# A change to a kernel

A Trainium2 kernel in raw Bass. Each change is traced through the code before it is run; then its result is given, and at the end why.

## The inputs

From the reference program:

~~~python
kernel_name = 'mk_adaln_d1_jaxref_r8_2d99ca'
_drawn_inputs = setup_inputs
def setup_inputs(seed: int=0):
    np.random.seed(seed)
    _w = jnp.asarray
    def _L0_attn_setup():
        import jax, jax.numpy as jnp
        import numpy as np
        B, S, D = (2, 256, 128)
        H = 16
        DK = 128
        DV = 128
        EPS = 1e-05
        key = jax.random.key(seed)
        k1, k2, k3, k4 = jax.random.split(key, 4)
        x = jax.random.normal(k1, (B, S, D), dtype=jnp.float32)
        Wq = jax.random.normal(k2, (DK, D), dtype=jnp.float32) * 0.02
        Wk = jax.random.normal(k3, (DK, D), dtype=jnp.float32) * 0.02
        Wv = jax.random.normal(k4, (DV, D), dtype=jnp.float32) * 0.02
        return {'x': x, 'Wq': Wq, 'Wk': Wk, 'Wv': Wv}
    _L0_attn_in = _L0_attn_setup()
    def _L0_ffn_setup():
        import jax, jax.numpy as jnp
        import numpy as np
        B, S, D, H, E, K = (2, 256, 128, 256, 8, 2)
        key = jax.random.key(seed)
        ks = jax.random.split(key, 8)
        s_in = 1.0 / np.sqrt(D)
        s_hid = 1.0 / np.sqrt(H)
        return {'x': jax.random.normal(ks[0], (B, S, D), dtype=jnp.float32), 'w1': jax.random.normal(ks[1], (E, D, H), dtype=jnp.float32) * s_in, 'b1': jax.random.normal(ks[2], (E, H), dtype=jnp.float32) * 0.01, 'w2': jax.random.normal(ks[3], (E, D, H), dtype=jnp.float32) * s_in, 'b2': jax.random.normal(ks[4], (E, H), dtype=jnp.float32) * 0.01, 'w3': jax.random.normal(ks[5], (E, H, D), dtype=jnp.float32) * s_hid, 'b3': jax.random.normal(ks[6], (E, D), dtype=jnp.float32) * 0.01, 'gate_w': jax.random.normal(ks[7], (D, E), dtype=jnp.float32) * s_in}
    _L0_ffn_in = _L0_ffn_setup()
    _L0_c = _w((lambda *s: np.random.randn(*s).astype(np.float32) * 0.05)(16, 128))
    _L0_wmod = _w((lambda *s: np.random.randn(*s).astype(np.float32) * 0.05)(128, 6 * 128) * 128 ** (-0.5))
    _d = {'L0_attn_x': _L0_attn_in['x'], 'L0_attn_Wq': _L0_attn_in['Wq'], 'L0_attn_Wk': _L0_attn_in['Wk'], 'L0_attn_Wv': _L0_attn_in['Wv'], 'L0_ffn_w1': _L0_ffn_in['w1'], 'L0_ffn_b1': _L0_ffn_in['b1'], 'L0_ffn_w2': _L0_ffn_in['w2'], 'L0_ffn_b2': _L0_ffn_in['b2'], 'L0_ffn_w3': _L0_ffn_in['w3'], 'L0_ffn_b3': _L0_ffn_in['b3'], 'L0_ffn_gate_w': _L0_ffn_in['gate_w'], 'L0_c': _L0_c, 'L0_wmod': _L0_wmod}
    _x0 = _d['L0_attn_x']
    _d['L0_attn_x'] = jax.random.normal(jax.random.fold_in(jax.random.key(seed), 1), (16, 512, 128), dtype=_x0.dtype)
    del _x0
    return _d
def setup_inputs(seed=0):
    import zlib
    import numpy as np
    out = dict(_drawn_inputs(seed))
    spreads = {}
    factors = {'L0_attn_Wq': 8.0,
     'L0_attn_Wk': 8.0,
     'L0_attn_Wv': 8.0,
     'L0_ffn_b1': 50.381,
     'L0_ffn_b2': 53.035,
     'L0_ffn_b3': 30.673}
    for name, (base, spread) in spreads.items():
        noise = np.random.default_rng([zlib.crc32(name.encode()), seed]).standard_normal(out[name].shape)
        drawn = base * np.exp(spread * noise) if base else spread * noise
        out[name] = jnp.asarray(drawn.astype(out[name].dtype))
    for name, factor in factors.items():
        out[name] = (out[name] * factor).astype(out[name].dtype)
    return out
~~~

## The kernel

This version passes the check below. Parts that the changes do not touch are left out, as marked.

~~~python
from contextlib import ExitStack
import numpy as np
import concourse.bass as bass
from concourse import mybir
F32 = mybir.dt.float32
BF16 = mybir.dt.bfloat16
F32R = mybir.dt.float32r
U32 = mybir.dt.uint32
I32 = mybir.dt.int32
ALU = mybir.AluOpType
ACT = mybir.ActivationFunctionType
AX_X = mybir.AxisListType.X
P = 128
NB, S, D = 16, 512, 128
HEADS, DK = 16, 8
G = D // DK
TOK = S // HEADS
PARTS = 3
Q_SLOTS = ((0, 3, 0), (3, 2, 1), (5, 1, 2))
K_SLOTS = (0, 3), (3, 2), (5, 1)
ROWS = 6 * DK
HALF = 64
N8 = HEADS // 2
QUADS = 16
STEPS = 4 * QUADS
LAG = 13
LOADS = 2 * len(Q_SLOTS)
MOVES = 2
PAIR = 2 * TOK
MCOLS = 32
BUFS = 3
TT = S // P
E, HID = 8, 256
HC = HID // P
EPS = 1e-5
GROUPS = ((0, 12), (12, 16))
BLK = 512
BT = BLK // P
BLOCKS = [((last - first) * S * 2 + E * (BLK - 1)) // BLK for first, last in GROUPS]
CAPS = [(last - first) * S + BLK for first, last in GROUPS]
BASES = [sum(E * cap for cap in CAPS[:g]) for g in range(len(GROUPS))]
SPARE = sum(E * cap for cap in CAPS)
WIDE = D + 2
AT_W, AT_TOKEN = D, D + 1
IDLE_TOKEN = 2 * NB * S
IDLE = 16
IDLE_STEP = 2 * 2 * TT
RING = 7
Y_RING = 4
W3B = HC * D + 2 * HC
TWO_ONES = 0x3F803F80
DMA = 16
def misc_uses(b):
    uses = [
        (0, "x_turn", b + 1, 0), (1, "max_rows", b - 1, 1), (2, "q", b + 1, 0), (3, "k", b + 1, 0),
        (4, "v", b + 1, 0), (5, "h_turn", b - 3, 0), (7, "logits", b - 3, 0), (8, "mean", b - 2, 0),
        (9, "max_rows", b, 0), (10, "var", b - 2, 0), (12, "pos", b - 3, 0), (15, "z_turn", b - 2, 0),
    ]
    if b == NB:
        uses = sorted(uses + [(3, "count", 0, 0)])
    return [u for u in uses if 0 <= u[2] < NB]
def misc_table():
    order = [("x_turn", 0, 0), ("q", 0, 0), ("k", 0, 0), ("v", 0, 0)]
    for b in range(NB + 1):
        order += [u[1:] for u in misc_uses(b)]
    order += [
        ("h_turn", 14, 0), ("logits", 14, 0), ("mean", 15, 0), ("pos", 14, 0), ("var", 15, 0), ("z_turn", 15, 0),
        ("h_turn", 15, 0), ("logits", 15, 0), ("pos", 15, 0), ("count", 1, 0),
    ]
    return {u: n for n, u in enumerate(order)}
MISC = misc_table()
def misc_index(what, b, g=0):
    return MISC[(what, b, g)]
def group_of(f):
    return 0 if f < GROUPS[0][1] else 1
def head(group, h):
    return h % 2, 2 * group + h // 2
def build(nc, x, wqT, wkT, wvT, w1, b1T, w2, b2T, w3, b3, gate_w, cT, wmod, out):
    ctx = ExitStack()
    with ctx:
        def sb(name, shape, dt=F32):
            return ctx.enter_context(nc.sbuf_tensor(name, shape, dt))
        def sem(name):
            return ctx.enter_context(nc.semaphore(name))
        def dram(name, shape, dt=F32):
            return nc.dram_tensor(name, shape, dt, kind="Internal").ap()
# ... lines 87 to 102 left out
        before = sb("before", [P, P])
# ... lines 104 to 117 left out
        mod = sb("mod", [P, 6, NB])
# ... lines 119 to 125 left out
        x_in = sb("x_in", [P, TT, D])
        x_stats = sb("x_stats", [P, TT, 6])
        x_mv = sb("x_mv", [P, TT, 2])
        x_ve = sb("x_ve", [P, TT])
        x_rstd = sb("x_rstd", [P, TT])
        x_shift = sb("x_shift", [P, TT])
        x_norm = sb("x_norm", [P, TT, D])
# ... lines 133 to 143 left out
        max_rows = sb("max_rows", [PARTS * MCOLS, P], BF16)
# ... lines 145 to 155 left out
        y_mean = sb("y_mean", [P, 1])
# ... lines 157 to 160 left out
        y_rstd = sb("y_rstd", [P, 1])
        y_scale = sb("y_scale", [P, 1])
# ... lines 163 to 175 left out
        logits = sb("logits", [P, TT, E])
# ... lines 177 to 207 left out
        with ExitStack() as attention:
            for i in range(BUFS):
                Qt.append(attention.enter_context(nc.sbuf_tensor(f"Qt{i}", [P, N8, S], BF16)))
                Kt.append(attention.enter_context(nc.sbuf_tensor(f"Kt{i}", [P, N8, S], BF16)))
# ... lines 212 to 232 left out
        bank = [ctx.enter_context(nc.psum_tensor(f"bank{i}", [P, S], F32)) for i in range(8)]
# ... lines 234 to 260 left out
        s_misc_full = sem("s_misc_full")
        s_misc_read = sem("s_misc_read")
        s_x_in = sem("s_x_in")
        s_x_stats = sem("s_x_stats")
        s_x_mv = sem("s_x_mv")
        s_x_ve = sem("s_x_ve")
        s_x_rstd = sem("s_x_rstd")
        s_x_shift = sem("s_x_shift")
        s_x_norm = sem("s_x_norm")
# ... lines 270 to 275 left out
        s_q_landed = sem("s_q_landed")
        s_k_landed = sem("s_k_landed")
        s_v_relaid = sem("s_v_relaid")
        s_v_loaded = sem("s_v_loaded")
# ... lines 280 to 300 left out
        s_y_rstd = sem("s_y_rstd")
        s_y_scale = sem("s_y_scale")
        s_y_shift = sem("s_y_shift")
        s_z = sem("s_z")
# ... lines 305 to 354 left out
        def over_stages(eng, stage):
            for b in range(NB + 1):
                stage(b, b % 2)
        def b_is(b, n):
            return isinstance(b, int) and b == n
        def has(b, first, last):
            return not isinstance(b, int) or first <= b <= last
        def later(b, n=1):
            return not isinstance(b, int) or b >= n
        N_CONST = 17
        TABLE = 15
        N_BLOCKS = sum(BLOCKS)
        def block_at_n(n):
            g = 0 if n < BLOCKS[0] else 1
            return g, n - sum(BLOCKS[:g])
        def scattered(eng, n):
            eng.wait_ge(s_y_scattered[n % Y_RING], (n // Y_RING + 1) * BT * DMA)
        def wait_apart(eng, semaphore, value):
            eng.wait_ge(semaphore, value)
        def split(eng, src, rest, parts, done, k):
            eng.tensor_copy(parts[:, 0], src).then_inc(done[0], 1)
            eng.wait_ge(done[0], k + 1)
            eng.tensor_tensor(rest, src, parts[:, 0], ALU.subtract).then_inc(done[1], 1)
            wait_apart(eng, done[1], k + 1)
            eng.tensor_copy(parts[:, 1], rest).then_inc(done[2], 1)
            eng.wait_ge(done[2], k + 1)
            eng.tensor_tensor(parts[:, 2], rest, parts[:, 1], ALU.subtract).then_inc(done[3], 1)
        def set_ones(eng, buf, done):
            for first in (32, HALF + 32):
# ... lines 384 to 386 left out
        def _(sp):
# ... lines 388 to 390 left out
            ):
                sp.dma_start(dst, src).then_inc(s_w, DMA)
            def x_load(b):
                if later(b):
                    wait_apart(sp, s_x_norm, TT * b)
                sp.dma_start(x_in[:], x[b].rearrange("(t p) c -> p t c", p=P)).then_inc(s_x_in, DMA)
            def front_store(b, what):
                if what == "x_turn":
                    wait_apart(sp, s_misc_read, misc_index("x_turn", b) + 1)
                    sp.dma_start(h_dram[b], hT[:]).then_inc(s_h_stored, DMA)
                if what == "q":
                    sp.wait_ge(s_split_q[3], b + 1)
                    for i in range(PARTS):
                        sp.dma_start(q_dram[i].rearrange("d n g s -> g d n s"),
                                     q_parts[:, i].rearrange("c (n s) -> c n s", s=TOK)).then_inc(s_q_stored, DMA)
                if what == "k":
                    sp.wait_ge(s_split_k[3], b + 1)
                    for i in range(PARTS):
                        sp.dma_start(k_dram[i].rearrange("d n g s -> g d n s"),
                                     k_parts[:, i].rearrange("c (n s) -> c n s", s=TOK)).then_inc(s_k_stored, DMA)
                if what == "v":
                    sp.wait_ge(s_misc_read, misc_index("v", b) + 1)
                    sp.dma_start(v_dram.rearrange("(t p) c -> p t c", p=P), v_f[:]).then_inc(s_v_stored, DMA)
            def q_load(b):
                buf = b % BUFS
                if b >= BUFS:
                    sp.wait_ge(s_b, (b - BUFS + 1) * STEPS)
                elif b:
                    sp.wait_ge(s_w_rest, 2)
                sp.wait_ge(s_q_stored, (b + 1) * PARTS * DMA)
                for a in range(2):
                    for slot, count, part in Q_SLOTS:
                        row = HALF * a + DK * slot
                        sp.dma_start(Qt[buf][row:row + DK * count].rearrange("r n q -> r (n q)"),
                                     q_dram[part:part + 1, :, N8 * a:N8 * a + N8]
                                     .rearrange("i d n g s -> i d (n g s)")
                                     .broadcast_to([count, DK, N8 * S])).then_inc(s_q_landed, DMA)
            def k_load(b):
                buf = b % BUFS
                if b >= BUFS:
                    sp.wait_ge(s_b, (b - BUFS + 1) * STEPS)
                elif b == 0:
                    sp.wait_ge(s_clear, 3)
                else:
                    sp.wait_ge(s_clear_odd, 2 * b)
                    sp.wait_ge(s_b3_stored, DMA)
                sp.wait_ge(s_k_stored, (b + 1) * PARTS * DMA)
                for a in range(2):
                    for slot, count in K_SLOTS:
                        row = HALF * a + DK * slot
                        sp.dma_start(Kt[buf][row:row + DK * count].rearrange("r n q -> r (n q)"),
                                     k_dram[0:count, :, N8 * a:N8 * a + N8]
                                     .rearrange("j d n g s -> (j d) (n g s)")).then_inc(s_k_landed, DMA)
            def v_load(b):
                if later(b):
                    wait_apart(sp, s_v_relaid, b)
                sp.wait_ge(s_v_stored, (b + 1) * DMA)
                for g in range(4):
                    sp.dma_start(
                        v_land[32 * g:32 * g + TOK].rearrange("p (n i) d -> p n (i d)", n=HEADS),
                        v_dram.rearrange("(n p) (g w) -> g p n w", p=TOK, g=4)[g]).then_inc(s_v_loaded, DMA)
            def back_load(b, par):
                if later(b):
                    sp.wait_ge(s_y, b)
                wait_apart(sp, s_h_stored, (b + 1) * DMA)
                sp.dma_start(h_back[:], h_dram[b]).then_inc(s_back, DMA)
                for i in range(2):
                    sp.wait_ge(s_o_stored[i], (b + 1) * 2 * DMA)
                for a in range(2):
                    for i in range(2):
                        row = 32 * (a + 2 * i)
                        sp.dma_start(den[HALF * a:HALF * a + HALF, TOK * i:TOK * i + TOK],
                                     o_dram[par, row + DK].rearrange("j (g s) -> j g s", s=TOK))\
                            .then_inc(s_den, DMA)
                for a in range(2):
                    for i in range(2):
                        row = 32 * (a + 2 * i)
                        sp.dma_start(num[:, 2 * a + i],
                                     o_dram[par, row:row + DK].rearrange("d j (g s) -> g d j s", s=TOK))\
                            .then_inc(s_back, DMA)
            def inv_store(b, par):
                sp.wait_ge(s_inv, b + 1)
                sp.dma_start(inv_dram[par].rearrange("g (k x) -> k g x", x=PAIR), inv[:]).then_inc(s_inv_stored, DMA)
            def inv_load(b, par):
                sp.wait_ge(s_inv_stored, (b + 1) * DMA)
                sp.dma_start(den_inv[:], inv_dram[par].rearrange("(g o) s -> g o s", o=1).broadcast_to([G, DK, S]))\
                   .then_inc(s_back, DMA)
            def x_back_load(b):
                if later(b):
                    wait_apart(sp, s_misc_read, misc_index("z_turn", b - 1) + 1)
                sp.dma_start(x_back[:], x[b].rearrange("(t p) c -> p t c", p=P)).then_inc(s_x_back, DMA)
            def x2_store(b):
                wait_apart(sp, s_misc_read, misc_index("z_turn", b) + 1)
                sp.dma_start(x2_dram[b].rearrange("(t p) c -> p t c", p=P), x2_out[:]).then_inc(s_x2_stored, DMA)
            def mod_load(f):
                if f >= 2:
                    sp.wait_ge(s_h_row, 2 * (f - 1))
                elif f == 0:
                    sp.wait_ge(s_mod_stored, DMA)
                sp.dma_start(mod_all[:, f % 2].rearrange("p j c -> p (j c)"), mod_dram[f:f + 1]
                             .broadcast_to([P, 3 * D])).then_inc(s_mod_all[f % 2], DMA)
            def idle_fill(k):
                sp.wait_ge(s_idle_row, k + 2)
                first = SPARE + IDLE_STEP * P * k
                sp.dma_start(rows_dram[first:first + IDLE_STEP * P].rearrange("(p j) c -> p (j c)", p=P),
                             rows[:].rearrange("p f k t c -> p (f k t c)")).then_inc(s_idle_filled, DMA)
            def idle_store(g):
                sp.wait_ge(s_table, TABLE * (g + 1))
                for e in range(E):
                    at = sp.value_load(idle_at[g][0:1, e:e + 1], min_val=0, max_val=SPARE)
                    idle = SPARE + e * BLK
                    sp.dma_start(rows_dram[bass.ds(at, BLK)], rows_dram[idle:idle + BLK]).then_inc(s_idle, DMA)
            def group_ready(g):
                for par in range(2):
                    count = sum(1 for f in range(GROUPS[g][1]) if f % 2 == par)
                    sp.wait_ge(s_scattered[par], 2 * TT * count * DMA)
                sp.wait_ge(s_idle, E * (g + 1) * DMA)
            def row_load(n):
# ... lines 509 to 531 left out
                sp.dma_start(y2_in[:, b % 2].rearrange("p t k c -> p t (k c)"),
                             y2_dram[2 * S * b:2 * S * (b + 1)].rearrange("(t p k) c -> p t (k c)", p=P, k=2))\
                    .then_inc(s_y2_in[b % 2], DMA)
            def f_store(b):
                sp.wait_ge(s_fin, b + 1)
                sp.dma_start(out[b].rearrange("(t p) c -> p t c", p=P), y_out[:, b % 2]).then_inc(s_out[b % 2], DMA)
            def stage(b, par):
                if has(b, 0, NB - 3):
                    x_load(b + 2)
                if has(b, 2, NB + 1):
                    x_back_load(b - 2)
                if has(b, 3, NB + 2):
                    x2_store(b - 3)
                    mod_load(b - 3)
                if has(b, 0, NB - 2):
                    front_store(b + 1, "x_turn")
                if b in (1, 2):
                    idle_fill(2 * b - 2)
                if has(b, 2, NB + 1):
                    inv_store(b - 2, par)
                    inv_load(b - 2, par)
                if b == NB:
                    idle_store(0)
                if has(b, 0, NB - 2):
                    front_store(b + 1, "q")
                    front_store(b + 1, "v")
                    q_load(b + 1)
                    front_store(b + 1, "k")
                    v_load(b + 1)
                    k_load(b + 1)
                if has(b, 1, NB):
                    back_load(b - 1, 1 - par)
                if b in (1, 2):
                    idle_fill(2 * b - 1)
            x_load(0)
            for dst, src in ((w_raw[0], w1), (w_raw[1], w2)):
                sp.dma_start(dst, src.rearrange("e i h -> i e h")).then_inc(s_expert_w, DMA)
            for c in range(HC):
                sp.dma_start(w3b_all[:, :, c * D:(c + 1) * D], w3[:, c * P:(c + 1) * P].rearrange("e p d -> p e d"))\
                    .then_inc(s_expert_w, DMA)
# ... lines 572 to 614 left out
        def _(pool):
# ... lines 616 to 644 left out
            pool.affine_select(out=first_e[:], in_=first_e[:], compare_op=ALU.is_ge, fill=0.0, base=0,
                               pattern=[[1, E], [-1, E]], channel_multiplier=0).then_inc(s_first_e, 1)
            def split_q(b):
                wait_apart(pool, s_misc_read, misc_index("q", b) + 1)
                if later(b):
                    wait_apart(pool, s_q_stored, b * PARTS * DMA)
                split(pool, q_f[:], q_rest[:], q_parts, s_split_q, b)
            def split_k(b):
                wait_apart(pool, s_misc_read, misc_index("k", b) + 1)
                if later(b):
                    wait_apart(pool, s_k_stored, b * PARTS * DMA)
                split(pool, k_f[:], k_rest[:], k_parts, s_split_k, b)
            def split_max(b, side):
                n = 2 * b + side
                pool.wait_ge(s_max, (n + 1) * STEPS // 2)
                if n:
                    pool.wait_ge(s_misc_full, misc_index("max_rows", (n - 1) // 2, (n - 1) % 2) + 1)
                split(pool, neg_max[:, side], max_rest[:], max_parts[:].rearrange("p a i n -> p i a n"), s_split_max, n)
            def relay_v(b, par):
                wait_apart(pool, s_v_loaded, (b + 1) * 4 * DMA)
                if later(b, 2):
                    wait_apart(pool, s_pv, (b - 1) * QUADS)
                pool.tensor_copy(Vt[:, par, :, 0:DK], v_land[:]).then_inc(s_v_relaid, 1)
            def x_power(b):
                pool.wait_ge(s_x_ve, b + 1)
                pool.tensor_tensor(x_rstd[:], x_ve[:], neg_half[:], ALU.pow).then_inc(s_x_rstd, 1)
            def y_power(b):
                pool.wait_ge(s_misc_read, misc_index("var", b) + 1)
                pool.tensor_tensor(y_rstd[:], y_ve[:], neg_half[:, 0:1], ALU.pow).then_inc(s_y_rstd, 1)
            def add_h(b):
                pool.wait_ge(s_back, (b + 1) * 6 * DMA)
                for a in range(2):
                    half = slice(S // 2 * a, S // 2 * (a + 1))
                    pool.tensor_tensor(attn[:, half].rearrange("p (j i s) -> p j i s", j=4, i=2),
                                       num[:, 2 * a:2 * a + 2].rearrange("p i (j s) -> p j i s", s=TOK),
                                       den_inv[:, half].rearrange("p (j i s) -> p j i s", j=4, i=2), ALU.mult)\
                        .then_inc(s_attn, 1)
                pool.wait_ge(s_attn, 2 * (b + 1))
                if later(b):
                    pool.wait_ge(s_z, b)
                pool.tensor_tensor(y[:], attn[:], h_back[:], ALU.add).then_inc(s_y, 1)
            def front_power(f):
                pool.wait_ge(s_f_ve, f + 1)
                pool.tensor_tensor(f_rstd[:], f_ve[:], neg_half[:], ALU.pow).then_inc(s_f_rstd, 1)
            def front_rows(f):
                par = f % 2
                front_power(f)
                pool.wait_ge(s_f_rstd, f + 1)
                pool.tensor_tensor(f_shift[:], f_mv[:, :, 0], f_rstd[:], ALU.mult).then_inc(s_f_shift, 1)
                pool.wait_ge(s_f_shift, f + 1)
                for t in range(TT):
                    pool.tensor_scalar(f_norm[:, t], x2_out[:, t], f_rstd[:, t:t + 1], f_shift[:, t:t + 1],
                                       ALU.mult, ALU.subtract).then_inc(s_f_norm, 1)
                pool.wait_ge(s_f_norm, TT * (f + 1))
                pool.wait_ge(s_mod_all[par], (f // 2 + 1) * DMA)
                pool.tensor_tensor(f_scaled[:], f_norm[:], mod_all[:, par, 1].unsqueeze(1).broadcast_to([P, TT, D]),
                                   ALU.mult).then_inc(s_f_scaled, 1)
                pool.wait_ge(s_f_scaled, f + 1)
                if f >= 2:
                    pool.wait_ge(s_scattered[par], 2 * TT * (f // 2) * DMA)
                else:
                    pool.wait_ge(s_idle_filled, IDLE * BLK // (IDLE_STEP * P) * DMA)
                for k in range(2):
                    pool.tensor_tensor(rows[:, par, k, :, 0:D], f_scaled[:],
                                       mod_all[:, par, 0].unsqueeze(1).broadcast_to([P, TT, D]), ALU.add)\
                        .then_inc(s_h_row, 1)
                tokens(f)
# ... lines 712 to 717 left out
            def idle_rows(k):
                pool.wait_ge(s_idle_row, 1)
                if k:
                    pool.wait_ge(s_idle_filled, k * DMA)
                pool.iota(rows[:].rearrange("p f k t c -> p (f k t) c")[:, :, AT_TOKEN].bitcast(I32), [[1, IDLE_STEP]],
                          base=IDLE_TOKEN + IDLE_STEP * P * k, channel_multiplier=IDLE_STEP).then_inc(s_idle_row, 1)
            def front_hits(f):
                par = f % 2
                starts = f in (first for first, last in GROUPS)
                pool.wait_ge(s_pick, 2 * (f + 1))
                if f:
                    pool.wait_ge(s_misc_full, misc_index("pos", f - 1) + 1)
                pool.tensor_tensor(hits[:], pick[:, 0], pick[:, 1], ALU.add).then_inc(s_hits, 1)
                pool.wait_ge(s_hits, f + 1)
                if starts:
                    pool.tensor_copy(ahead[:, par, 0], region[:, group_of(f)]).then_inc(s_ahead, 1)
                else:
                    pool.tensor_copy(ahead[:, par, 0], in_all[:, group_of(f)]).then_inc(s_ahead, 1)
                for t in range(1, TT + 1):
                    pool.wait_ge(s_ahead, (TT + 1) * f + t)
                    to = ahead[:, par, t] if t < TT else in_all[:, group_of(f)]
                    pool.tensor_tensor(to, ahead[:, par, t - 1], hits[:, t - 1], ALU.add).then_inc(s_ahead, 1)
                pool.wait_ge(s_ahead, (TT + 1) * (f + 1))
            def front_slots(f):
                par = f % 2
                pool.wait_ge(s_slot_f, f + 1)
                if f:
                    pool.wait_ge(s_scattered[1 - par], 2 * TT * ((f + 1) // 2) * DMA)
                pool.tensor_copy(slot[:], slot_f[:]).then_inc(s_slot, 1)
                pool.wait_ge(s_score, 3 * (f + 1))
                pool.tensor_copy(rows[:, par, :, :, AT_W], score[:]).then_inc(s_w_col, 1)
                pool.wait_ge(s_slot, f + 1)
                pool.wait_ge(s_w_col, f + 1)
                pool.wait_ge(s_h_row, 2 * (f + 1))
                pool.wait_ge(s_token, 2 * (f + 1))
            def scatter(f, k):
                for t in range(TT):
                    pool.indirect_dma_start(rows_dram, bass.IndirectOffsetOnAxis(ap=slot[:, k, t:t + 1], axis=0),
                                            rows[:, f % 2, k, t], None).then_inc(s_scattered[f % 2], DMA)
            def stage(b, par):
                if has(b, 1, NB):
                    split_max(b - 1, 1)
                if has(b, 0, NB - 1):
                    relay_v(b, par)
                if has(b, 4, NB):
                    scatter(b - 4, 1)
                if has(b, 3, NB):
                    front_rows(b - 3)
                if b in (1, 2):
                    idle_rows(2 * b - 2)
                if has(b, 0, NB - 2):
                    split_q(b + 1)
                if has(b, 2, NB + 1):
                    add_h(b - 2)
                if has(b, 0, NB - 2):
                    split_k(b + 1)
                if b in (1, 2):
                    idle_rows(2 * b - 1)
                if has(b, 0, NB - 1):
                    split_max(b, 0)
                if has(b, 3, NB):
                    front_hits(b - 3)
                if has(b, 0, NB - 3):
                    x_power(b + 2)
                if has(b, 2, NB + 1):
                    y_power(b - 2)
                if has(b, 3, NB):
                    front_slots(b - 3)
                    scatter(b - 3, 0)
            x_power(0)
            pool.wait_ge(s_x_rstd, 1)
            set_ones(pool, 1, s_clear_odd)
            set_ones(pool, 2, s_clear_odd)
# ... lines 791 to 820 left out
        def _(dve):
# ... lines 822 to 826 left out
            def modulation():
# ... lines 828 to 835 left out
                link(dve.tensor_scalar(mod_abs[:], mod_abs[:], 0.25, None, ALU.max))
                dve.tensor_tensor(gates, mod_sign[:], mod_abs[:], ALU.mult).then_inc(s_mod, 1)
                dve.wait_ge(s_mod_turn, 1)
                dve.tensor_copy(mod_rows[:].rearrange("b j c -> b (j c)"), misc[0:NB, 0:3 * D]).then_inc(s_mod_rows, 1)
            def aggregate(st, mv, ve, k, s_st, s_mv, s_ve):
                wait_apart(dve, s_st, TT * (k + 1))
                for t in range(TT):
                    dve.bn_aggr(mv[:, t], st[:, t]).then_inc(s_mv, 1)
                dve.wait_ge(s_mv, TT * (k + 1))
                dve.tensor_scalar(ve[:], mv[:, :, 1], EPS, None, ALU.add).then_inc(s_ve, 1)
            def front_stats(b, tiles):
                if tiles[0] == 0:
                    dve.wait_ge(s_x_in, (b + 1) * DMA)
                for t in tiles:
                    dve.bn_stats(x_stats[:, t], x_in[:, t]).then_inc(s_x_stats, 1)
            def front_shift(b):
                dve.wait_ge(s_x_rstd, b + 1)
                if later(b):
                    dve.wait_ge(s_x_norm, TT * b)
                dve.scalar_tensor_tensor(x_shift[:], x_mv[:, :, 0], -1.0, x_rstd[:], ALU.mult, ALU.mult)\
                    .then_inc(s_x_shift, 1)
            def maxima(b, r):
                g, c = r // 4, r % 4
                side = g // 2
                if r % 8 == 0 and b >= 1:
                    dve.wait_ge(s_split_max[3], 2 * b + side - 1)
                for h in range(4):
                    a, n = head(g, h)
                    m = b * STEPS + 4 * r + h
                    col = 4 * (n % 4) + c
                    dve.wait_ge(s_a, m + 1)
                    dve.tensor_reduce(neg_max[:, side, a, col:col + 1], score_a[m % 3][:],
                                      AX_X, ALU.max, negate=True).then_inc(s_max, 1)
            def end_inv(b):
                dve.wait_ge(s_den, (b + 1) * 4 * DMA)
                if later(b):
                    dve.wait_ge(s_inv_stored, b * DMA)
                dve.reciprocal(inv[:], den[:]).then_inc(s_inv, 1)
            def end_stats(b):
                dve.wait_ge(s_y, b + 1)
                dve.bn_stats(y_stats[:], y[:]).then_inc(s_y_stats, 1)
                wait_apart(dve, s_y_stats, b + 1)
                dve.bn_aggr(y_mv[:], y_stats[:]).then_inc(s_y_mv, 1)
            def end_dev(b):
                dve.wait_ge(s_misc_full, misc_index("mean", b) + 1)
                dve.tensor_copy(y_mean[:], misc[:, 0:1]).then_inc(s_misc_read, 1)
                dve.wait_ge(s_misc_read, misc_index("mean", b) + 1)
                dve.tensor_tensor(y_dev[:], y_mv[:, 0:1], y_mean[:], ALU.subtract).then_inc(s_y_dev, 1)
                dve.wait_ge(s_y_dev, b + 1)
                dve.tensor_tensor(y_dev2[:], y_dev[:], y_dev[:], ALU.mult).then_inc(s_y_dev2, 1)
                dve.wait_ge(s_y_dev2, b + 1)
                dve.tensor_tensor(y_sq[:], y_dev2[:], y_mv[:, 1:2], ALU.add).then_inc(s_y_sq, 1)
            def end_var(b):
                dve.wait_ge(s_misc_full, misc_index("var", b) + 1)
                dve.tensor_scalar(y_ve[:], misc[:, 0:1], EPS, None, ALU.add).then_inc(s_misc_read, 1)
            def end_shift(b):
                dve.wait_ge(s_y_rstd, b + 1)
                if later(b):
                    dve.wait_ge(s_z, b)
                dve.tensor_tensor(y_scale[:], mod[:, 2, bass.ds(b, 1)], y_rstd[:], ALU.mult).then_inc(s_y_scale, 1)
                dve.wait_ge(s_y_scale, b + 1)
                dve.scalar_tensor_tensor(y_shift[:], y_mean[:], -1.0, y_scale[:], ALU.mult, ALU.mult)\
                    .then_inc(s_y_shift, 1)
            def end_x2(b):
                dve.wait_ge(s_misc_full, misc_index("z_turn", b) + 1)
                if later(b):
                    dve.wait_ge(s_x2_stored, b * DMA)
# ... lines 903 to 906 left out
            def front_x2(f):
                dve.wait_ge(s_misc_read, misc_index("z_turn", f) + 1)
                for t in range(TT):
                    dve.bn_stats(f_stats[:, t], x2_out[:, t]).then_inc(s_f_stats, 1)
# ... lines 911 to 913 left out
            def front_rows(f):
                par = f % 2
                dve.wait_ge(s_f_norm, TT * (f + 1))
                dve.wait_ge(s_mod_all[par], (f // 2 + 1) * DMA)
                dve.tensor_tensor(f_scaled[:], f_norm[:], mod_all[:, par, 1].unsqueeze(1).broadcast_to([P, TT, D]),
                                  ALU.mult).then_inc(s_f_scaled, 1)
                dve.wait_ge(s_f_scaled, f + 1)
                dve.wait_ge(s_scattered[par], 2 * TT * (f // 2) * DMA)
                dve.tensor_tensor(rows[:, par, 0, :, 0:D], f_scaled[:],
                                  mod_all[:, par, 0].unsqueeze(1).broadcast_to([P, TT, D]), ALU.add).then_inc(s_h_row, 1)
            def front_shift2(f):
                dve.wait_ge(s_f_rstd, f + 1)
                dve.scalar_tensor_tensor(f_shift[:], f_mv[:, :, 0], -1.0, f_rstd[:], ALU.mult, ALU.mult).then_inc(s_f_shift, 1)
# ... lines 927 to 956 left out
            def front_score(f):
                dve.wait_ge(s_gap_exp, f + 1)
                dve.tensor_scalar(gap_sum[:], gap_exp[:], 1.0, None, ALU.add).then_inc(s_score, 1)
                dve.wait_ge(s_score, 3 * f + 1)
                if f:
                    dve.wait_ge(s_w_col, f)
                dve.reciprocal(score[:, 0], gap_sum[:]).then_inc(s_score, 1)
                dve.wait_ge(s_score, 3 * f + 2)
                dve.tensor_tensor(score[:, 1], gap_exp[:], score[:, 0], ALU.mult).then_inc(s_score, 1)
            def front_place(f):
                dve.wait_ge(s_misc_full, misc_index("pos", f) + 1)
                dve.tensor_tensor(placed[:], pick[:], misc[:, 0:TT * E].rearrange("p (t e) -> p t e", e=E)
                                  .unsqueeze(1).broadcast_to([P, 2, TT, E]), ALU.mult).then_inc(s_misc_read, 1)
                dve.wait_ge(s_misc_read, misc_index("pos", f) + 1)
                if f:
                    dve.wait_ge(s_slot, f)
                dve.tensor_reduce(slot_f[:], placed[:], AX_X, ALU.add).then_inc(s_slot_f, 1)
            def table(g):
# ... lines 975 to 983 left out
                put(dve.tensor_copy(idle_at[g][:], misc[0:1, 0:E]))
                dve.tensor_tensor(n_f[:], misc[0:1, 0:E], region[0:1, g], ALU.subtract).then_inc(s_misc_read, 1)
                dve.wait_ge(s_misc_read, misc_index("count", g) + 1)
                put(dve.tensor_scalar(n_i[:], n_f[:], float(BLK - 1), None, ALU.add))
                put(dve.tensor_scalar(blocks_i[:], n_i[:], 9, None, ALU.logical_shift_right))
# ... lines 989 to 1004 left out
            def stage(b, par):
                for r in range(QUADS):
                    if b == NB and r == 4:
                        table(0)
                    if has(b, 3, NB):
                        if r == 0:
                            front_x2(b - 3)
                        if r == 8:
                            front_top(b - 3)
                        if r == 9:
                            front_pick(b - 3)
                        if r == 11:
                            front_score(b - 3)
                        if r == 13:
                            front_place(b - 3)
                    if has(b, 0, NB - 3):
                        if r in (8, 9):
                            front_stats(b + 2, range(2 * (r - 8), 2 * (r - 8) + 2))
                        if r == 10:
                            aggregate(x_stats, x_mv, x_ve, b + 2, s_x_stats, s_x_mv, s_x_ve)
                        if r == 13:
                            front_shift(b + 2)
                    if has(b, 2, NB + 1):
                        if r == 2:
                            end_inv(b - 2)
                        if r == 7:
                            end_stats(b - 2)
                        if r == 9:
                            end_dev(b - 2)
                        if r == 11:
                            end_var(b - 2)
                        if r == 13:
                            end_shift(b - 2)
                    if has(b, 0, NB - 1):
                        maxima(b, r)
                    if r == 15 and has(b, 2, NB + 1):
                        end_x2(b - 2)
            def first_front():
                modulation()
# ... lines 1044 to 1048 left out
            set_ones(dve, 0, s_clear)
            dve.wait_ge(s_misc_read, misc_index("q", 0) + 1)
            split(dve, q_f[:], q_rest[:], q_parts, s_split_q, 0)
            dve.wait_ge(s_misc_read, misc_index("k", 0) + 1)
            split(dve, k_f[:], k_rest[:], k_parts, s_split_k, 0)
            front_stats(1, range(TT))
# ... lines 1055 to 1126 left out
        def _(act):
# ... lines 1128 to 1130 left out
            def evacuate(what, b, g=0):
                act.wait_ge(s_misc_full, misc_index(what, b, g) + 1)
                if what == "x_turn":
                    if later(b):
                        act.wait_ge(s_h_stored, b * DMA)
                    ins = act.activation(hT[:], misc[:], ACT.Identity, bias=mod[:, 0, bass.ds(b, 1)],
                                         scale=mod[:, 1, bass.ds(b, 1)])
                if what == "q":
                    if later(b):
                        act.wait_ge(s_split_q[1], b)
                    ins = act.activation(q_f[:], misc[:], ACT.Copy)
                if what == "k":
                    if later(b):
                        act.wait_ge(s_split_k[1], b)
                    ins = act.activation(k_f[:], misc[:], ACT.Copy)
                if what == "v":
                    if later(b):
                        act.wait_ge(s_v_stored, b * DMA)
                    ins = act.activation(v_f[:].rearrange("p t c -> p (t c)"), misc[:], ACT.Copy)
                if what == "max_rows":
                    if g or later(b):
                        act.wait_ge(s_max_moved, (2 * b + g) * MOVES * DMA)
                    ins = act.activation(max_rows[:], misc_bf[0:PARTS * MCOLS, 0:P], ACT.Copy)
                if what == "h_turn":
                    if later(b):
                        act.wait_ge(s_misc_full, misc_index("logits", b - 1) + 1)
                    ins = act.activation(h2T[:], misc[:], ACT.Copy)
                ins.then_inc(s_misc_read, 1)
            def front_norm(b, tiles):
                if tiles[0] == 0:
                    act.wait_ge(s_x_shift, b + 1)
                    if later(b):
                        act.wait_ge(s_misc_full, misc_index("x_turn", b - 1) + 1)
                for t in tiles:
                    act.activation(x_norm[:, t], x_in[:, t], ACT.Identity, bias=x_shift[:, t:t + 1],
                                   scale=x_rstd[:, t:t + 1]).then_inc(s_x_norm, 1)
            def end_z(b):
                act.wait_ge(s_y_shift, b + 1)
                if later(b):
                    act.wait_ge(s_misc_full, misc_index("z_turn", b - 1) + 1)
                act.activation(z[:], y[:], ACT.Identity, bias=y_shift[:], scale=y_scale[:]).then_inc(s_z, 1)
            def max_move(b, side):
                act.wait_ge(s_misc_read, misc_index("max_rows", b, side) + 1)
                for a in range(2):
                    row, at = HALF * a + ROWS, PARTS * MCOLS // 2 * a
                    act.dma_start(Qt[b % BUFS][row:row + PARTS, 4 * side:4 * side + 4]
                                  .rearrange("i n (c p) -> i (n c) p", p=P),
                                  max_rows[at:at + PARTS * MCOLS // 2]).then_inc(s_max_moved, DMA)
            def exps(b, j, halfway):
                if j >= 2 or later(b):
# ... lines 1181 to 1192 left out
            def o_store(b, g):
                act.wait_ge(s_o, 4 * b + g + 1)
                act.dma_start(o_dram[b % 2, :, g], o_sb[:, g % 2]).then_inc(s_o_stored[g % 2], DMA)
            def front_gap(f):
                act.wait_ge(s_gap, f + 1)
                if f:
                    act.wait_ge(s_score, 3 * f)
                act.activation(gap_exp[:], top_gap[:], ACT.Exp, scale=-1.0).then_inc(s_gap_exp, 1)
            def stage(b, par):
                def before(r):
                    for q, what, ub, g in misc_uses(b):
                        if q == r - 1 and what in ("x_turn", "q", "k", "v", "max_rows", "h_turn"):
                            evacuate(what, ub, g)
                    if r in (14, 15) and has(b, 0, NB - 3):
                        front_norm(b + 2, (2 * (r - 14), 2 * (r - 14) + 1))
                    if r == 14 and has(b, 2, NB):
                        end_z(b - 2)
                    if r == 10 and has(b, 3, NB):
                        front_gap(b - 3)
                def halfway(r):
                    for q, what, ub, g in misc_uses(b):
                        if q == r - 1 and what == "max_rows":
                            max_move(ub, g)
                    done = r - 1 + QUADS - LAG
                    if 1 <= r <= LAG + 1 and done % 4 == 0 and has(b, 1, NB):
                        o_store(b - 1, done // 4 - 1)
                for r in range(QUADS):
                    before(r)
                    if r < LAG and has(b, 1, NB):
                        exps(b - 1, r + QUADS - LAG, lambda: halfway(r))
                    elif r >= LAG and has(b, 0, NB - 1):
                        exps(b, r - LAG, lambda: halfway(r))
                    else:
                        halfway(r)
                    if r <= LAG and (r + QUADS - LAG) % 4 == 0 and has(b, 1, NB):
                        copy_o(b - 1, (r + QUADS - LAG) // 4 - 1)
# ... lines 1229 to 1392 left out
            def stage(b, par):
                for r in range(QUADS):
                    for h in range(4):
                        if has(b, 0, NB - 1):
                            pass_a(b, r, h)
                        if r < LAG and has(b, 1, NB):
                            pass_b(b - 1, r + QUADS - LAG, h)
                        if r >= LAG and has(b, 0, NB - 1):
                            pass_b(b, r - LAG, h)
                        if h == 1:
                            for q, what, ub, g in misc_uses(b):
                                if q == r:
                                    fill(what, ub, g)
                    if r <= LAG and has(b, 1, NB):
                        values(b - 1, 1 - par, r + QUADS - LAG - 1)
                    if r > LAG and has(b, 0, NB - 1):
                        values(b, par, r - LAG - 1)
# ... lines 1410 to 1468 left out
def kernel(**inputs):
# ... lines 1470 to 1481 left out
    args = {n[3:]: nc.dram_tensor(n, v.shape, F32, kind="ExternalInput").ap() for n, v in laid.items()}
    args["out"] = nc.dram_tensor("out", (NB, S, D), F32, kind="ExternalOutput").ap()
# ... lines 1484 to 1486 left out
~~~

## The check

Each version is built for the chip and then run in the instruction-level simulator with its race detector on. The run must end, and the outputs must be finite and agree with the reference within bounds. A version can fail by a data race, a semaphore race, a deadlock, NaN or inf, wrong values, a read of memory that it has not written, or a refusal by the build. The simulator fills memory that was never written with NaN and refuses most reads of bytes that still belong to an earlier tile.

## Change 1, to the kernel above

~~~diff
--- before.py
+++ after.py
@@ -50,15 +50,20 @@
 W3B = HC * D + 2 * HC
 TWO_ONES = 0x3F803F80
 DMA = 16
+FRONT = ("x_turn", "q", "k", "v")
 def misc_uses(b):
     uses = [
-        (0, "x_turn", b + 1, 0), (1, "max_rows", b - 1, 1), (2, "q", b + 1, 0), (3, "k", b + 1, 0),
-        (4, "v", b + 1, 0), (5, "h_turn", b - 3, 0), (7, "logits", b - 3, 0), (8, "mean", b - 2, 0),
-        (9, "max_rows", b, 0), (10, "var", b - 2, 0), (12, "pos", b - 3, 0), (15, "z_turn", b - 2, 0),
+        (1, "max_rows", b - 1, 1), (5, "h_turn", b - 3, 0), (7, "logits", b - 3, 0), (12, "pos", b - 3, 0), (8, "mean", b - 2, 0),
+        (9, "max_rows", b, 0), (10, "var", b - 2, 0), (15, "z_turn", b - 2, 0),
     ]
+    uses += [(q, what, b + 2, 0) for q, what in ((3, "x_turn"), (4, "q"), (6, "k"), (11, "v"))]
+    if b == 0:
+        uses = [u for u in uses if u[2] == 0]
+        uses += [(q, what, 1, 0) for q, what in enumerate(FRONT)]
+        uses += [(q, what, 2, 0) for q, what in zip((6, 7, 8, 11), FRONT)]
     if b == NB:
-        uses = sorted(uses + [(3, "count", 0, 0)])
-    return [u for u in uses if 0 <= u[2] < NB]
+        uses.append((3, "count", 0, 0))
+    return sorted(u for u in uses if 0 <= u[2] < NB)
 def misc_table():
     order = [("x_turn", 0, 0), ("q", 0, 0), ("k", 0, 0), ("v", 0, 0)]
     for b in range(NB + 1):
@@ -400,16 +405,19 @@
                     sp.dma_start(h_dram[b], hT[:]).then_inc(s_h_stored, DMA)
                 if what == "q":
                     sp.wait_ge(s_split_q[3], b + 1)
+                    sp.wait_ge(s_q_landed, b * LOADS * DMA)
                     for i in range(PARTS):
                         sp.dma_start(q_dram[i].rearrange("d n g s -> g d n s"),
                                      q_parts[:, i].rearrange("c (n s) -> c n s", s=TOK)).then_inc(s_q_stored, DMA)
                 if what == "k":
                     sp.wait_ge(s_split_k[3], b + 1)
+                    sp.wait_ge(s_k_landed, b * LOADS * DMA)
                     for i in range(PARTS):
                         sp.dma_start(k_dram[i].rearrange("d n g s -> g d n s"),
                                      k_parts[:, i].rearrange("c (n s) -> c n s", s=TOK)).then_inc(s_k_stored, DMA)
                 if what == "v":
                     sp.wait_ge(s_misc_read, misc_index("v", b) + 1)
+                    sp.wait_ge(s_v_loaded, b * 4 * DMA)
                     sp.dma_start(v_dram.rearrange("(t p) c -> p t c", p=P), v_f[:]).then_inc(s_v_stored, DMA)
             def q_load(b):
                 buf = b % BUFS
@@ -535,30 +543,39 @@
             def f_store(b):
                 sp.wait_ge(s_fin, b + 1)
                 sp.dma_start(out[b].rearrange("(t p) c -> p t c", p=P), y_out[:, b % 2]).then_inc(s_out[b % 2], DMA)
+            def front(b):
+                for what in FRONT:
+                    front_store(b, what)
+            def loads(b):
+                q_load(b)
+                v_load(b)
+                k_load(b)
             def stage(b, par):
-                if has(b, 0, NB - 3):
-                    x_load(b + 2)
+                if b == 0:
+                    x_load(2)
+                    front(1)
+                    loads(1)
                 if has(b, 2, NB + 1):
                     x_back_load(b - 2)
                 if has(b, 3, NB + 2):
                     x2_store(b - 3)
                     mod_load(b - 3)
-                if has(b, 0, NB - 2):
-                    front_store(b + 1, "x_turn")
-                if b in (1, 2):
-                    idle_fill(2 * b - 2)
+                if has(b, 1, NB - 2):
+                    q_load(b + 1)
+                    v_load(b + 1)
+                if has(b, 0, NB - 4):
+                    x_load(b + 3)
                 if has(b, 2, NB + 1):
                     inv_store(b - 2, par)
                     inv_load(b - 2, par)
+                if has(b, 1, NB - 2):
+                    k_load(b + 1)
                 if b == NB:
                     idle_store(0)
-                if has(b, 0, NB - 2):
-                    front_store(b + 1, "q")
-                    front_store(b + 1, "v")
-                    q_load(b + 1)
-                    front_store(b + 1, "k")
-                    v_load(b + 1)
-                    k_load(b + 1)
+                if b in (1, 2):
+                    idle_fill(2 * b - 2)
+                if has(b, 0, NB - 3):
+                    front(b + 2)
                 if has(b, 1, NB):
                     back_load(b - 1, 1 - par)
                 if b in (1, 2):
@@ -668,9 +685,24 @@
             def x_power(b):
                 pool.wait_ge(s_x_ve, b + 1)
                 pool.tensor_tensor(x_rstd[:], x_ve[:], neg_half[:], ALU.pow).then_inc(s_x_rstd, 1)
+            def x_normal(b):
+                pool.wait_ge(s_x_rstd, b + 1)
+                pool.wait_ge(s_misc_full, misc_index("x_turn", b - 1) + 1)
+                for t in range(TT):
+                    pool.tensor_scalar(x_norm[:, t], x_in[:, t], x_mv[:, t, 0:1], x_rstd[:, t:t + 1],
+                                       ALU.subtract, ALU.mult).then_inc(s_x_norm, 1)
             def y_power(b):
                 pool.wait_ge(s_misc_read, misc_index("var", b) + 1)
                 pool.tensor_tensor(y_rstd[:], y_ve[:], neg_half[:, 0:1], ALU.pow).then_inc(s_y_rstd, 1)
+            def y_normal(b):
+                pool.wait_ge(s_y_rstd, b + 1)
+                if b:
+                    pool.wait_ge(s_z, b)
+                pool.tensor_tensor(y_scale[:], mod[:, 2, b:b + 1], y_rstd[:], ALU.mult).then_inc(s_y_scale, 1)
+                pool.wait_ge(s_y_scale, b + 1)
+                if b:
+                    pool.wait_ge(s_misc_full, misc_index("z_turn", b - 1) + 1)
+                pool.tensor_scalar(z[:], y[:], y_mean[:], y_scale[:], ALU.subtract, ALU.mult).then_inc(s_z, 1)
             def add_h(b):
                 pool.wait_ge(s_back, (b + 1) * 6 * DMA)
                 for a in range(2):
@@ -765,22 +797,32 @@
                     front_rows(b - 3)
                 if b in (1, 2):
                     idle_rows(2 * b - 2)
-                if has(b, 0, NB - 2):
-                    split_q(b + 1)
+                if b == 0:
+                    split_q(1)
+                    split_k(1)
+                    x_power(2)
+                    x_normal(2)
+                if has(b, 1, NB - 3):
+                    split_q(b + 2)
                 if has(b, 2, NB + 1):
                     add_h(b - 2)
-                if has(b, 0, NB - 2):
-                    split_k(b + 1)
+                if has(b, 1, NB - 3):
+                    split_k(b + 2)
                 if b in (1, 2):
                     idle_rows(2 * b - 1)
                 if has(b, 0, NB - 1):
                     split_max(b, 0)
+                if b == 0:
+                    split_q(2)
+                    split_k(2)
                 if has(b, 3, NB):
                     front_hits(b - 3)
-                if has(b, 0, NB - 3):
-                    x_power(b + 2)
+                if has(b, 0, NB - 4):
+                    x_power(b + 3)
+                    x_normal(b + 3)
                 if has(b, 2, NB + 1):
                     y_power(b - 2)
+                    y_normal(b - 2)
                 if has(b, 3, NB):
                     front_slots(b - 3)
                     scatter(b - 3, 0)
@@ -846,11 +888,13 @@
             def front_stats(b, tiles):
                 if tiles[0] == 0:
                     dve.wait_ge(s_x_in, (b + 1) * DMA)
+                    if b >= 2:
+                        dve.wait_ge(s_x_norm, TT * b)
                 for t in tiles:
                     dve.bn_stats(x_stats[:, t], x_in[:, t]).then_inc(s_x_stats, 1)
             def front_shift(b):
                 dve.wait_ge(s_x_rstd, b + 1)
-                if later(b):
+                if b:
                     dve.wait_ge(s_x_norm, TT * b)
                 dve.scalar_tensor_tensor(x_shift[:], x_mv[:, :, 0], -1.0, x_rstd[:], ALU.mult, ALU.mult)\
                     .then_inc(s_x_shift, 1)
@@ -878,6 +922,8 @@
                 dve.bn_aggr(y_mv[:], y_stats[:]).then_inc(s_y_mv, 1)
             def end_dev(b):
                 dve.wait_ge(s_misc_full, misc_index("mean", b) + 1)
+                if b:
+                    dve.wait_ge(s_z, b)
                 dve.tensor_copy(y_mean[:], misc[:, 0:1]).then_inc(s_misc_read, 1)
                 dve.wait_ge(s_misc_read, misc_index("mean", b) + 1)
                 dve.tensor_tensor(y_dev[:], y_mv[:, 0:1], y_mean[:], ALU.subtract).then_inc(s_y_dev, 1)
@@ -1017,13 +1063,14 @@
                             front_score(b - 3)
                         if r == 13:
                             front_place(b - 3)
-                    if has(b, 0, NB - 3):
+                    if b == 0 and r == 2:
+                        front_stats(2, range(TT))
+                        aggregate(x_stats, x_mv, x_ve, 2, s_x_stats, s_x_mv, s_x_ve)
+                    if has(b, 0, NB - 4):
                         if r in (8, 9):
-                            front_stats(b + 2, range(2 * (r - 8), 2 * (r - 8) + 2))
+                            front_stats(b + 3, range(2 * (r - 8), 2 * (r - 8) + 2))
                         if r == 10:
-                            aggregate(x_stats, x_mv, x_ve, b + 2, s_x_stats, s_x_mv, s_x_ve)
-                        if r == 13:
-                            front_shift(b + 2)
+                            aggregate(x_stats, x_mv, x_ve, b + 3, s_x_stats, s_x_mv, s_x_ve)
                     if has(b, 2, NB + 1):
                         if r == 2:
                             end_inv(b - 2)
@@ -1033,8 +1080,6 @@
                             end_dev(b - 2)
                         if r == 11:
                             end_var(b - 2)
-                        if r == 13:
-                            end_shift(b - 2)
                     if has(b, 0, NB - 1):
                         maxima(b, r)
                     if r == 15 and has(b, 2, NB + 1):
@@ -1165,7 +1210,7 @@
                     act.activation(x_norm[:, t], x_in[:, t], ACT.Identity, bias=x_shift[:, t:t + 1],
                                    scale=x_rstd[:, t:t + 1]).then_inc(s_x_norm, 1)
             def end_z(b):
-                act.wait_ge(s_y_shift, b + 1)
+                act.wait_ge(s_y_shift, 1)
                 if later(b):
                     act.wait_ge(s_misc_full, misc_index("z_turn", b - 1) + 1)
                 act.activation(z[:], y[:], ACT.Identity, bias=y_shift[:], scale=y_scale[:]).then_inc(s_z, 1)
@@ -1203,10 +1248,6 @@
                     for q, what, ub, g in misc_uses(b):
                         if q == r - 1 and what in ("x_turn", "q", "k", "v", "max_rows", "h_turn"):
                             evacuate(what, ub, g)
-                    if r in (14, 15) and has(b, 0, NB - 3):
-                        front_norm(b + 2, (2 * (r - 14), 2 * (r - 14) + 1))
-                    if r == 14 and has(b, 2, NB):
-                        end_z(b - 2)
                     if r == 10 and has(b, 3, NB):
                         front_gap(b - 3)
                 def halfway(r):
~~~

### Trace

1. The hunks, in diff order.
   - `misc_uses`: the PSUM `misc` schedule. Fronts run two batches ahead at q = 3, 4, 6, 11; stage 0 has two fronts; the list is sorted.
   - `front_store`: waits on `s_q_landed`, `s_k_landed`, `s_v_loaded`, guarding `q_dram`, `k_dram`, `v_dram`.
   - SP `stage`: reordered; `front(b+2)`, `x_load(b+3)`, loads for b+1 early.
   - Pool: new `x_normal` (`x_norm`, `s_x_norm`) and `y_normal` (`y_scale`, `z`, `s_z`); splits for b+2.
   - DVE: waits in `front_stats` and `end_dev`; stats for b+3; `front_shift` and `end_shift` leave the stages.
   - ACT: `end_z` waits for 1; `front_norm` and `end_z` leave the stages.

2. The `misc` order. Stage 0 keeps only batch 0 from the base list, `max_rows(0,0)` at 9. It adds front 1 at 0, 1, 2, 3 and front 2 at 6, 7, 8, 11. Stage 1 brings front 3; a middle stage b runs max_rows 1, x_turn 3, q 4, h_turn 5, k 6, logits 7, mean 8, max_rows 9, var 10, v 11, pos 12, z_turn 15. Stage 13 brings front 15 and stage 14 filters 16. There are no ties in q, so the table and the fill loop agree. Stage 16 puts count at 3, read by `table(0)` at DVE r = 4. ACT evacuates at `q == r - 1`, and no ACT use has q = 15. The body of `fill` is left out; its order follows this list.

3. Trip counts. `x_load`: 2 in stage 0, then b+3 for b = 0..12, giving 3..15. `x_power`/`x_normal` and stats: the same set. `split_q`/`split_k`: 1 and 2 in stage 0, 3..15 for b = 1..13. `front`: 1, then 2..15. Loads: 1, then 2..15 for b = 1..14. Each batch occurs once.

4. Can a store overwrite `q_dram` before batch b+1 is loaded? In stage b, `front(b+2)` comes after `q_load(b+1)` and waits for (b+2)·LOADS·DMA on `s_q_landed`, which covers loads 0..b+1. `s_k_landed` does the same, and `s_v_loaded` waits for (b+2)·4·DMA. At b = 0 the prologue wait is for 0 and passes.

5. Do the early loads let two transfers fill one semaphore count? The Trainium skill's DMA page warns that increments of two DMAs in flight can meet one wait. `q_load(b+1)` follows `front(b+1)` of the previous stage, which waited until loads 0..b had all landed. Stage 0 has `front(1)` before `loads(1)`. For v, `s_v_relaid` adds another gate. Stores are serial too: ACT's x_turn evacuation waits for b·DMA on `s_h_stored`, and `split_q(b)` waits for every earlier q store.

6. The x chain on first trips. `x_load(2)` waits for `s_x_norm` 8 from ACT. DVE r = 2 waits for `s_x_in` 48 and `s_x_norm` 8, then writes `x_stats`, `x_mv`, `x_ve`. Pool `x_power(2)` waits for `s_x_ve` 3; `x_normal(2)` waits for `s_x_rstd` 3 and for x_turn(1) to be full, then raises `s_x_norm` to 12. Is `x_mv` overwritten while Pool reads it? `front_stats(3)` waits for `s_x_norm` 12 ahead of `aggregate`, and `x_power(3)` needs the `s_x_ve` that follows. `x_in` is reloaded only at 12. In a middle trip the last of these waits is TT·(b+3). Pool sees the `x_in` bytes through DVE, which itself waited for the load.

7. The arithmetic: `(x - mean) * rstd` equals `x*rstd - mean*rstd`. For z, `(y - y_mean) * y_scale` equals the old scale and shift. Operands are SBUF with [P,1] scalars, so the Pool ban on PSUM is not touched.

8. The y chain. `y_normal(b)` follows `y_power(b)`, which waits until var is read; that DVE read follows the copy into `y_mean`. The next `y_mean` and `y_ve` writes come after `end_dev`'s `dve.wait_ge(s_z, b)`. `y_scale` waits for `s_z` b, `z` for z_turn(b-1) full, and `add_h` still waits for `s_z` before rewriting `y`.

9. Last batch. Pool has made 15 increments of `s_y_scale` and `s_z`. `piece` is left out, but the printed `end_shift(15)` would wait for `s_y_rstd` 16 and `s_z` 15, make `s_y_scale` 16 and make the first `s_y_shift` increment. `end_z`'s `act.wait_ge(s_y_shift, 1)` matches that.

10. Which waits left ACT with `end_z(b-2)`? They implied that `add_h(b-2)` was over, which matters for `o_dram[b % 2]`. Does `o_store(b, 0)` at stage b+1, r = 2, now race with `back_load(b-2)`? Just before it, `before(2)` waits for max_rows(b,1) to be full, later in `misc` order than mean(b-2). The mean is of `y(b-2)` statistics: `end_stats` waits for `s_y`, and `add_h` waited for all six `s_back` loads. The mean is read by `end_dev`, after `end_stats` on DVE, and each `misc` use follows the earlier read. The reads of `o_dram` are therefore over.

11. The waits that left DVE with `front_shift` and `end_shift` covered `x_ve`, `x_mv`, `y_ve`. Steps 6 and 8 give each a `s_x_norm` or `s_z` wait.

12. Deadlock in stage 0? SP: `front(1)` needs q(1), k(1) read and split by Pool, then v(1). Pool reaches `split_q(1)` after `relay_v(0)`. `loads(1)` waits for `s_w_rest`, `s_clear_odd`, `s_b3_stored`; no printed stage raises these, so they come from before the stage loops. `x_load(3)` follows, and DVE needs it at r = 8. Pool's `x_normal(2)` stands before `split_max(0,0)`, so x_turn(2) at r = 6 is fed. `split_q(2)` waits for `s_q_stored` 96, from `front(1)`; ACT's q(2) evacuation waits for `s_split_q[1]` 2, made by `split_q(1)`.

13. Stages 1 and 2. Pool `idle_rows(0)` precedes `split_q(3)`; SP `idle_fill(0)` precedes `front(3)`. `idle_rows(1)` waits for `s_idle_filled` 16, from that fill, and `idle_fill(1)` is after `back_load(0)`. In stage 2, `idle_rows(2)` waits for 32, issued in stage 1. `back_load(1)` waits for `s_y` 1 from `add_h(0)`, which needs `inv_load(0)`, placed before `front(4)`.

14. A middle stage. `v_load(b+1)` needs `relay_v(b)`, whose v load was issued in stage b-1. `k_load(b+1)` needs `s_b` (b-1)·64, reached in PE stage b-1. `split_k(b+2)`, behind `add_h(b-2)`, needs k at 6; `add_h` needs `inv_load`, which precedes `front(b+2)`. ACT's v(b+2) evacuation at r = 12 needs the v store of stage b-1. z_turn(b-2) at r = 15 needs `y_normal(b-2)`, behind `x_normal(b+3)`, whose stats are from r = 10 and whose x_turn(b+2) is at r = 3. No edge returns to a later point.

15. Weighing. The riskiest new access is the early reuse of the single DRAM staging tensors with fronts two batches ahead, closed by `sp.wait_ge(s_q_landed, b * LOADS * DMA)` and its siblings. Second is Pool's read of `x_mv` and `y_mean`, closed by the new DVE waits. What remains is in the left-out `fill`, `piece` and prologue. A pass is the forecast.

Verdict before the run: it passes the check (chance of passing: 88 in 100).

### Result

The version passed the check.

## Why change 1 passed

A near version deadlocked:

~~~text
DeadlockException: Deadlock detected!
simulate(): machine quiescent with 55 timeline(s) still parked — deadlock:
  core 0 I-14813: parked on SemWait { wait: SyncWait { sync_type: semaphore, id: 151, ant_name: Some("s_split_max3"), wait_mode: sem_ge_imm, wait_value: Some(3), wait_reg: None }, receive_overhead_ns: 29 }
  core 0 I-202: parked on SemWait { wait: SyncWait { sync_type: semaphore, id: 122, ant_name: Some("s_misc_read"), wait_mode: sem_ge_imm, wait_value: Some(19), wait_reg: None }, receive_overhead_ns: 0 }
  core 0 I-2875: parked on SemWait { wait: SyncWait { sync_type: semaphore, id: 207, ant_name: Some("s_idle_filled"), wait
~~~

From that version to this one:

~~~diff
--- before.py
+++ after.py
@@ -573,4 +573,6 @@
                 if b == NB:
                     idle_store(0)
+                if b in (1, 2):
+                    idle_fill(2 * b - 2)
                 if has(b, 0, NB - 3):
                     front(b + 2)
@@ -578,5 +580,4 @@
                     back_load(b - 1, 1 - par)
                 if b in (1, 2):
-                    idle_fill(2 * b - 2)
                     idle_fill(2 * b - 1)
             x_load(0)
~~~

It could most easily have broken in stage 1, on SP. Pool runs `idle_rows(0)`, `split_q(3)`, `split_k(3)`, `idle_rows(1)` and only then `split_max(1, 0)`. `idle_rows(1)` waits for `s_idle_filled` 16, which `idle_fill(0)` supplies. In this version `idle_fill(2 * b - 2)` stands before `front(b + 2)`.

The near version issues it after `front(3)` and `back_load(0)`. `front(3)` ends with `v`, which waits for `misc_index("v", 3) + 1`. Counted through the table, `v` of batch 3 has index 18, so the wait is for 19, as the message prints for `s_misc_read`. Index 17 before it is `max_rows` of batch 1, side 0. That fill needs `split_max(1, 0)`, which stands behind `idle_rows(1)`. The cycle closes: SP waits for the v read, that read waits for Pool, and Pool waits for the fill that SP has not issued.

The other two parked waits fit. `s_split_max3` at 3 waits for the third split, `split_max(1, 0)`. It is likely the TensorE fill of `max_rows` of batch 1, side 0, whose body is not printed: `maxima(2, 0)` has the same wait value, but DVE cannot reach it, because the remaining stage 1 scores come after that fill on the TensorE queue. `s_idle_filled` is printed without its value, and is likely Pool's wait for 16. The body of `fill` is not printed. The rule comes from the code: queues run in order, and `misc` has one fixed order.

The trace in hindsight. The forecast was right. Step 13 decided it: "SP `idle_fill(0)` precedes `front(3)`" and "`idle_rows(1)` waits for `s_idle_filled` 16, from that fill". It did not say why the position matters: v(3) at q = 11 sits behind max_rows(1,0) at q = 9, and so behind Pool's `split_max(1, 0)`. Step 15 ranked DRAM staging as the riskiest access, yet the near version fails on this order.

Steps 2, 9 and 12 lean on the left-out `fill`, `piece` and prologue. For these inputs the pass settles those doubts in the simulator only; a chip was not run.

To carry over. When a store sequence on one queue is lengthened or moved to wait for a later `misc` use, check each transfer queued behind it. If another engine waits for that transfer before producing an earlier `misc` use, the two queues deadlock.
